# A change to a kernel

A Trainium2 kernel in raw Bass. Each change is traced through the code before it is run; then its result is given, and at the end why.

## The inputs

From the reference program:

~~~python
kernel_name = 'mk_gnn_ffn_d1_gnn_r16_c94e8f'
~~~

The reference program's inputs, by name, type and shape:

~~~text
x: float32 [3125, 768]
src: int32 [50000]
dst: int32 [50000]
L0_gnn_W1: float32 [768, 768]
L0_gnn_a_src1: float32 [8, 96]
L0_gnn_a_dst1: float32 [8, 96]
L0_gnn_b1: float32 [768]
L0_gnn_W2: float32 [768, 768]
L0_gnn_a_src2: float32 [1, 768]
L0_gnn_a_dst2: float32 [1, 768]
L0_gnn_b2: float32 [768]
L0_ffn_router_w: float32 [8, 768]
L0_ffn_probe_w: float32 [24, 768]
L0_ffn_router_emb: float32 [8, 24]
L0_ffn_fatigue: float32 [8]
L0_ffn_energy: float32 [8]
L0_ffn_w_fast1: float32 [8, 768, 192]
L0_ffn_w_slow1: float32 [8, 768, 192]
L0_ffn_h_fast1: float32 [8, 768, 192]
L0_ffn_m_gate1: float32 [8]
L0_ffn_b1: float32 [8, 192]
L0_ffn_w_fast2: float32 [8, 192, 768]
L0_ffn_w_slow2: float32 [8, 192, 768]
L0_ffn_h_fast2: float32 [8, 192, 768]
L0_ffn_m_gate2: float32 [8]
L0_ffn_b2: float32 [8, 768]
~~~

## The kernel

This version passes the check below. Parts that the changes do not touch are left out, as marked.

~~~python
import concourse.bass as bass
from concourse import mybir
from contextlib import ExitStack
P = 128
N, C, E = 3125, 768, 50000
NB = -(-N // P)
NP = NB * P
KC = C // P
NT = 392
EP = NT * P
RING = 14
UN = 14
BATCH = 7
AHEAD = 4
WIN = 64
WIN_BITS = 6
GUESS = 0x5f3759df
NW = NP // WIN
# ... lines 19 to 40 left out
US = 7
SCAN_AT = 8
STORES_BEFORE1 = 10
EARLY = 8
OPEN_AT1 = 15
HEADS = (8, 1)
ROW = 776
# ... lines 48 to 51 left out
NE, HID, DR = 8, 192, 24
EH = NE * HID
# ... lines 54 to 56 left out
SB = 5
XB = 4
RB = 7
PLACES = 4
TOP = 2
HB = HID - P
TILES = (TOP * NP + NE * (P - 1)) // P
TU = 3
RW = NE + DR + NE + 1
# ... lines 66 to 68 left out
f32, i32, u32, u16, bf16 = mybir.dt.float32, mybir.dt.int32, mybir.dt.uint32, mybir.dt.uint16, mybir.dt.bfloat16
ALU = mybir.AluOpType
ACT = mybir.ActivationFunctionType
AX = mybir.AxisListType.X
# ... lines 73 to 75 left out
        self.eng, self.sem, self.base, self.n = eng, sem, 0, 0
    def step(self, ins, hold=None):
        self.n += 1
        ins.then_inc(self.sem, 1)
        self.eng.wait_ge(self.sem, self.base + self.n)
        if hold:
            self.eng.sem_inc(hold, 1)
# ... lines 83 to 88 left out
def gnn_ffn(nc, io, out):
    with ExitStack() as ctx:
        def sb(name, shape, dt=f32):
            return ctx.enter_context(nc.sbuf_tensor(name, shape, dt))
        part_sems, parts_run = [], [0]
        ids = sorted(nc.free_semaphores)
        def sem(name):
            half = len(ids) // 2
            assert len(part_sems) < half
            part_sems.append(nc.alloc_semaphore(name=name, num=ids[parts_run[0] % 2 * half + len(part_sems)]))
            return part_sems[-1]
# ... lines 100 to 104 left out
        def dram(name, shape):
            return nc.dram_tensor(name, shape, f32).ap()
# ... lines 107 to 112 left out
        mid_norm = dram("mid_norm", (NP, C))
# ... lines 114 to 117 left out
        spare = big[:, KC * EH + NE * C:KC * NP]
        wg = sb("wg", [P, KC, C])
        ring = sb("ring", [P, 7 * ROW])
        edges = sb("edges", [P, 4 * NT * 8])
        w2b = edges[:, 4 * NT * 8 - NE * C:4 * NT * 8]
        work = sb("work", [P, 2 * ROW + 6 * C])
        at = [0]
        def part(n, of=work):
            at[0] += n
            assert at[0] <= of.shape[1]
            return of[:, at[0] - n:at[0]]
        raw = [part(ROW) for _ in range(2)]
# ... lines 130 to 145 left out
        iota_f = sb("iota_f", [P, P])
        ident = sb("ident", [P, P])
# ... lines 148 to 164 left out
        stats = sb("stats", [P, 12])
# ... lines 166 to 170 left out
        mid_stats = sb("mid_stats", [P, NB, 2])
        slot_idx = sb("slot_idx", [P, TOP, NB], i32)
        tile_exp = sb("tile_exp", [1, TILES + 1], i32)
        acc = ctx.enter_context(nc.psum_tensor("acc", [P, 4, 512], f32))
        tps = ctx.enter_context(nc.psum_tensor("tps", [P, 2, 512], f32))
        mps = ctx.enter_context(nc.psum_tensor("mps", [P, 2, 512], f32))
        narrow = [mps[:, sl % 2, sl // 2 * P:(sl // 2 + 1) * P] for sl in range(SB)]
        bank_user = (1, 3, 2, 2, 2)
        def blocks(eng, body, st=None, steps=0, first=0, last=NB):
# ... lines 180 to 189 left out
        def fives(eng, body, st=None, steps=0):
# ... lines 191 to 196 left out
        def pipelined(eng, stages, st=None, steps=0):
            deepest, turns = max(lag for _, lag in stages), NB // SB
            assert turns * SB == NB
            def place(turn, j):
# ... lines 201 to 214 left out
            for j in range(deepest):
                place(turns, j)
        def attention_weights(st, l, k, j, w, vec, prod):
            H = HEADS[l]
# ... lines 219 to 224 stand in the diff
                @block.sync
                def _(sp):
                    for dst, name in ((src_p, "src_p"), (src_t, "src_t"), (bend, "dst_last")):
                        sp.dma_start(dst[:, :], io[name]).then_inc(misc, 16)
# ... lines 229 to 239 left out
        def features():
            H = HEADS[0]
            L = "_f0"
            in_ld = [sem(f"in{j}" + L) for j in range(RB)]
            sq_in, sq_out, shift_ready, xn_ready, xT_ps, h_ready, lT_ps, lT_ready, al_ps, al_ready, tab_st, w_in, wa_done, chain_v = (
                sem(n + L) for n in ("sq_in", "sq_out", "shift", "xn", "xT_ps", "h", "lT_ps", "lT", "al_ps", "al", "tab_st", "w_in", "wa_done", "dve"))
# ... lines 246 to 248 left out
            has_ready, row_ps, row_copied, open_set, open_in, open_ps = (
                sem(n + L) for n in ("has", "row_ps", "row_copied", "open_set", "open_in", "open_ps"))
            low_in, low_done, low_st, zero_set, zero_st = (sem(n + L) for n in ("low_in", "low_done", "low_st", "zero_set", "zero_st"))
            def cutter(of):
                at = [0]
                def spot(n):
                    at[0] += n
                    assert at[0] <= of.shape[1], (at[0], of.shape)
                    return of[:, at[0] - n:at[0]]
                return spot
# ... lines 259 to 289 left out
                    def load(b):
                        sp.dma_start(rows[b % RB], io["x"][b * P:(b + 1) * P, :]).then_inc(in_ld[b % RB], 16)
# ... lines 292 to 467 left out
                    def transposes(b):
                        pe.wait_ge(xn_ready, b + 1)
                        if b >= 2:
                            pe.wait_ge(h_ready, b - 1)
                        for k in range(KC):
                            m = nc.tensor.transpose(banks[b % 2][:, k // 3, (k % 3) * P:(k % 3 + 1) * P],
                                                    xn[b % 3][:, k * P:(k + 1) * P], ident[:, :])
                        m.then_inc(xT_ps, 1)
# ... lines 476 to 555 left out
        def features_next():
            H = HEADS[0]
            L = "_f1"
# ... lines 559 to 569 left out
            unit_in, unit_hebb, unit_fast = ([sem(f"{n}{h}" + L) for h in range(EARLY)] for n in ("unit_in", "unit_hebb", "unit_fast"))
# ... lines 571 to 574 left out
            def part(name, j):
                return io[name][j:j + 1, :, :].rearrange("a p n -> (a p) n")
# ... lines 577 to 579 left out
                    def load(b):
                        sp.dma_start(rows[b % RB], agg_raw[b * P:(b + 1) * P, :]).then_inc(in_ld[b % RB], 16)
# ... lines 582 to 639 left out
                    def transposes(b):
                        pe.wait_ge(y_ready, b + 1)
                        if b >= 3:
                            pe.wait_ge(h_ready, b - 2)
                        for k in range(KC):
                            m = nc.tensor.transpose(banks[b % 3][:, k // 3, (k % 3) * P:(k % 3 + 1) * P],
                                                    y[b % 3][:, k * P:(k + 1) * P], ident[:, :])
                        m.then_inc(yT_ps, 1)
# ... lines 648 to 700 left out
        def products_scores_first():
            H = HEADS[0]
            L = "_p"
# ... lines 704 to 717 left out
            def spot(n):
                at[0] += n
                assert at[0] <= 3 * EW
                return edges[:, at[0] - n:at[0]]
# ... lines 722 to 956 left out
        def products_scores():
            L = "_q"
# ... lines 959 to 964 left out
            unit_in, unit_hebb, unit_fast, unit_st = ([sem(f"{n}{h}" + L) for h in range(US)] for n in ("unit_in", "unit_hebb", "unit_fast", "unit_st"))
# ... lines 966 to 972 left out
            def spot(n):
                at[0] += n
                assert at[0] <= edges.shape[1]
                return edges[:, at[0] - n:at[0]]
# ... lines 977 to 1004 left out
                    def part(name, j):
                        return io[name][EARLY + j:EARLY + j + 1, :, :].rearrange("a p n -> (a p) n")
# ... lines 1007 to 1026 left out
                    def load(j):
                        if j >= US:
                            sp.wait_ge(unit_st[j % US], j // US * 16)
                        sp.dma_start(unit[j % US], io["w_slow"][EARLY + j:EARLY + j + 1, :, :].rearrange("a p n -> (a p) n")).then_inc(unit_in[j % US], 16)
# ... lines 1031 to 1235 left out
        def aggregate():
            H = HEADS[0]
            L = "_a0"
# ... lines 1239 to 1248 left out
            with nc.Block() as block:
# ... lines 1250 to 1296 left out
                def _(pe):
# ... lines 1298 to 1337 left out
                    with pe.Fori(0, TURNS) as i:
                        pe.load(bits_reg, open_bits[0:1, ds(i, 1)])
                        bits = pe.snap(bits_reg[0], min_val=0, max_val=(1 << UN) - 1)
                        for k in range(0, UN, 2):
# ... lines 1342 to 1346 left out
                            with pe.Else():
                                bank = pe.snap(bank_reg, min_val=0, max_val=1)
# ... lines 1349 to 1357 left out
                def _(act):
                    def next_hot(q):
                        if q < NW:
                            if q >= 3:
                                act.wait_ge(open_mm, q - 1)
                            nc.scalar.activation(next_x[q % 2], hot_open[:, q * WIN:(q + 1) * WIN], ACT.Copy).then_inc(open_ready, 1)
                    act.sem_inc(flushed, 1)
# ... lines 1365 to 1367 left out
                    for b in range(NB):
# ... lines 1369 to 1379 left out
                        act.dma_start(agg_raw[b * P:(b + 1) * P, :], raw[b % 2]).then_inc(st_out[b % 2], 16)
                    for j in range(2):
                        act.wait_ge(st_out[j], 16 * ((NB + 1 - j) // 2))
        def aggregate_rows():
            L = "_a1"
            row_in = [sem(f"row_in{k}" + L) for k in range(RING)]
            hot_ready, open_ready, tile_mm, open_mm, ones_set, table_ready = (
                sem(n + L) for n in ("hot_ready", "open_hot", "tile_mm", "open_mm", "ones", "tile_table"))
# ... lines 1388 to 1394 stand in the diff
                    for j in range(2)]
            bias_ps, row_ps = acc[:, 2:4, 0:C // 2], mps[:, :, 0:C // 2]
            at = [0]
            def spot(n):
                at[0] += n
                assert at[0] <= edges.shape[1]
                return edges[:, at[0] - n:at[0]]
            ex, bias = spot(NT), spot(C)
            xs = [spot(C) for _ in range(XB)]
# ... lines 1404 to 1409 stand in the diff
                    nc.gpsimd.memset(zeros, 0.0).then_inc(zero_set, 1)
                    pool.wait_ge(ones_set, 1)
                    for t in range(NT):
# ... lines 1413 to 1415 left out
                        pool.indirect_dma_start(rows[k][:, 0:C], None, feat_tab[1],
                                                bass.IndirectOffsetOnAxis(ap=src_t[:, t:t + 1], axis=0)).then_inc(row_in[k], 16)
                @block.sync
                def _(sp):
# ... lines 1420 to 1436 stand in the diff
                    st = Steps(dve, chain_v)
                    def halves(x):
                        return x.rearrange("p (c n) -> p c n", c=2)
                    V.tensor_scalar_mul(neg_dst, dst_rel[:, :], -1.0)
                    V.tensor_scalar_mul(neg_ex, ex, -1.0).then_inc(table_ready, 1)
# ... lines 1442 to 1447 stand in the diff
                                dve.wait_ge(open_mm, q - 1)
                            V.tensor_scalar(next_x[q % 2], iota_f[:, 0:WIN], dst_open[:, q:q + 1], ex_open[:, q:q + 1],
                                            ALU.is_equal, ALU.mult).then_inc(open_ready, 1)
                    dve.sem_inc(flushed, 1)
                    next_hot(1)
# ... lines 1453 to 1464 stand in the diff
                            for c in range(WPB):
                                n = CHUNK + ZC if c == WPB - 1 else CHUNK
                                ins = V.tensor_copy(r[w * WIN:(w + 1) * WIN, c * CHUNK:c * CHUNK + n],
                                                    acc[c * WIN:(c + 1) * WIN, q % 2, 0:n])
                            ins.then_inc(flushed, 1)
                            next_hot(q + 3)
# ... lines 1471 to 1479 stand in the diff
                        st.step(V.tensor_scalar(guess, v.bitcast(i32), 1, None, ALU.logical_shift_right))
                        st.step(V.tensor_scalar(guess, guess, -1, GUESS, ALU.mult, ALU.add))
                        y = guess.bitcast(f32)
                        for _ in range(3):
# ... lines 1484 to 1493 stand in the diff
                        row = rows[k]
                        for c in range(WPB):
                            n = CHUNK + ZC if c == WPB - 1 else CHUNK
                            m = nc.tensor.matmul(acc[c * WIN:(c + 1) * WIN, bank, 0:n], hot, row[:, c * CHUNK:c * CHUNK + n],
# ... lines 1498 to 1502 left out
                    for c in range(WPB):
# ... lines 1504 to 1509 stand in the diff
                    pe.reg_mov(bank_reg, 0)
                    def added(i, k, bank):
# ... lines 1512 to 1514 left out
                        sums(onehot[:, k, :], k, bank, False).then_inc(tile_mm, 1)
                    def opened(b, k, bank):
# ... lines 1517 to 1522 stand in the diff
                            added(i, k, 1)
                        with pe.Else():
                            added(i, k, 0)
                        with pe.If(b1 > b0):
                            with pe.Fori(b0 + 1, b1 + 1) as b:
                                pe.reg_mov(bank_reg, b & 1)
                                bank = pe.snap(bank_reg, min_val=0, max_val=1)
# ... lines 1530 to 1533 left out
                    with pe.Fori(0, TURNS) as i:
                        pe.load(bits_reg, open_bits[0:1, ds(i, 1)])
                        bits = pe.snap(bits_reg[0], min_val=0, max_val=(1 << UN) - 1)
                        for k in range(0, UN, 2):
# ... lines 1538 to 1542 left out
                            with pe.Else():
                                bank = pe.snap(bank_reg, min_val=0, max_val=1)
                                with pe.If(bank > 0):
                                    added(i, k, 1)
                                    added(i, k + 1, 1)
# ... lines 1548 to 1555 stand in the diff
                    for i in range(TURNS):
                        for j in range(2):
# ... lines 1558 to 1560 left out
                            for k in range(BATCH):
                                ins = nc.scalar.activation(gaps[j][:, k, :], iota_f[:, 0:WIN], ACT.Abs,
                                                           bias=neg_dst[:, first + k:first + k + 1])
# ... lines 1564 to 1567 left out
                            for k in range(BATCH):
                                ins = nc.scalar.activation(onehot[:, j * BATCH + k, :], gaps[j][:, k, :], ACT.Relu,
                                                           bias=ex[:, first + k:first + k + 1],
                                                           scale=neg_ex[:, first + k:first + k + 1])
                            ins.then_inc(hot_ready, 1)
        slots = wgf[:, 0:3 * TILES].rearrange("p (c t) -> p c t", c=3)
# ... lines 1574 to 1587 stand in the diff
                    at[0] += n
                    assert at[0] <= of.shape[1], (at[0], of.shape)
# ... lines 1590 to 1599 stand in the diff
            nine = spot(4 * NE)
# ... lines 1601 to 1638 stand in the diff
                    sp.wait_ge(b1_in, 16)
                @block.gpsimd
                def _(pool):
                    st = Steps(pool, tick_p)
                    nc.gpsimd.iota(token, pattern=[[P, NB]], base=1, channel_multiplier=1, allow_small_or_imprecise_dtypes=True)
                    st.step(nc.gpsimd.memset(tri, 1.0))
# ... lines 1645 to 1810 stand in the diff
                    st.step(V.tensor_scalar_add(v1[2], v1[1], 1.0))
                    st.step(V.reciprocal(v1[2], v1[2]))
                    V.tensor_copy(gate[0], v1[2])
                    V.tensor_tensor(gate[1], v1[1], v1[2], ALU.mult)
                    dve.wait_ge(rank_ps, 1)
# ... lines 1816 to 1838 left out
                    for n in range(TOP * NB):
                        b, c = n // TOP, n % TOP
                        if n >= PLACES:
                            dve.wait_ge(place_used, n - PLACES + 1)
# ... lines 1843 to 1846 left out
                        ins.then_inc(place_ready, 1)
# ... lines 1848 to 1853 left out
                    dve.wait_ge(place_used, TOP * NB)
# ... lines 1855 to 1860 left out
        def experts():
            L = "_e"
            xT_ps, xT_ready, h_ps, h_used, hid_ready, hT_ps, hT_ready, y_ps, y_ready = (
                sem(n + L) for n in ("xT_ps", "xT_ready", "h_ps", "h_used", "hid", "hT_ps", "hT_ready", "y_ps", "y_ready"))
            x_in = [sem(f"x_in{k}" + L) for k in range(TU)]
            y_st = [[sem(f"y_st{c}{k}" + L) for k in range(TU)] for c in range(2)]
            chain_v, tick_v, y_free = sem("dve" + L), sem("tick_v" + L), sem("y_free" + L)
            W = HID + 1
            at = [0]
            def spot(n):
                at[0] += n
                assert at[0] <= 6 * C
                return edges[:, at[0] - n:at[0]]
# ... lines 1874 to 1913 left out
                    def transposes(t, k, turn):
                        pe.wait_ge(x_in[k], turn * 16 + 16)
                        pe.wait_ge(xT_ready, t + 1)
                        for c in range(KC):
                            m = nc.tensor.transpose(tps[:, c // 3, (c % 3) * P:(c % 3 + 1) * P],
                                                    x_rows[k][:, c * P:(c + 1) * P], ident[:, :])
                        m.then_inc(xT_ps, 1)
# ... lines 1921 to 2035 left out
    src, dst = np.asarray(inputs["src"]), np.asarray(inputs["dst"])
    src = np.concatenate([src, np.zeros(EP - E, src.dtype)])
    dst = np.concatenate([dst, np.full(EP - E, NP - 1, dst.dtype)])
# ... lines 2039 to 2053 left out
    for name, part in (("w_fast", "w_fast"), ("w_slow", "w_slow"), ("w_hebb", "h_fast")):
# ... lines 2055 to 2068 left out
    io = {k: nc.dram_tensor("in_" + k, a.shape, mybir.dt.from_np(a.dtype), kind="ExternalInput").ap()
          for k, a in arrays.items()}
# ... lines 2071 to 2074 left out
~~~

## The check

Each version is built for the chip and then run in the instruction-level simulator with its race detector on. The run must end, and the outputs must be finite and agree with the reference within bounds. A version can fail by a data race, a semaphore race, a deadlock, NaN or inf, wrong values, a read of memory that it has not written, or a refusal by the build. The simulator fills memory that was never written with NaN and refuses most reads of bytes that still belong to an earlier tile.

## Change 1, to the kernel above

~~~diff
--- before.py
+++ after.py
@@ -219,6 +219,12 @@
             st.step(nc.vector.tensor_tensor(prod, w, vec, ALU.mult))
             st.step(nc.vector.tensor_reduce(wa[:, ds(k, 1), j * H:(j + 1) * H].rearrange("p a h -> p (a h)"),
                                             prod.rearrange("p (h c) -> p h c", h=H), AX, ALU.add))
+        at[0] = 0
+        rw = part(KC * RW, spare).rearrange("p (k n) -> p k n", k=KC)
+        const8, gain = part(NE, spare), part(NE, spare)
+        logits = part(NB * RW, spare).rearrange("p (b n) -> p b n", b=NB)
+        KEPT = at[0]
+        assert KEPT + 2 * C <= spare.shape[1]
         def setup():
             misc, made = sem("setup_in"), sem("setup_pool")
             with nc.Block() as block:
@@ -1388,7 +1394,10 @@
             flushed, zero_set, batch_mm, apart = (sem(n + L) for n in ("flushed", "zero_set", "batch_mm", "apart"))
             chain_v, bias_in, norm_ready = (sem(n + L) for n in ("dve", "bias_in", "norm_ready"))
             x_in = [sem(f"x_in{j}" + L) for j in range(XB)]
-            norm_st = [sem(f"norm_st{j}" + L) for j in range(XB)]
+            norm_st, out_st = sem("norm_st" + L), [sem(f"out_st{j}" + L) for j in range(2)]
+            x_used, row_ready, xT_ps, xT_ready, lg_ps, lg_ready = (
+                sem(n + L) for n in ("x_used", "row", "xT_ps", "xT_ready", "lg_ps", "lg_ready"))
+            const_in, emb_ready, k_ps, k_ready = (sem(n + L) for n in ("const_in", "emb_ready", "k_ps", "k_ready"))
             guess = open_tile[:, :]
             neg_dst, neg_ex = big[:, 0:NT], big[:, NT:2 * NT]
             gaps = [big[:, 2 * NT + j * BATCH * WIN:2 * NT + (j + 1) * BATCH * WIN].rearrange("p (t n) -> p t n", t=BATCH)
@@ -1404,6 +1413,14 @@
             part = spot(1)
             rows = msg_rows + [spot(ROW) for _ in range(RING - len(msg_rows))]
             assert at[0] <= 2 * NT * 8
+            at[0] = 2 * NT * 8
+            emb_all, emb_tmp, emb8, probe, embT, fat, sq8 = (spot(n) for n in (NE * DR, NE * DR, DR, C, NE, NE, DR))
+            v9, half9 = spot(NE + 1), spot(NE + 1)
+            guess9 = spot(NE + 1).bitcast(i32)
+            emb_ps, probe_ps = mps[:, 0, 3 * P:3 * P + NE], mps[:, 1, 3 * P:3 * P + KC * NE]
+            nr, xT_flat = spare[:, KEPT:KEPT + C], spare[:, KEPT + C:KEPT + 2 * C]
+            xTs = xT_flat.rearrange("p (k n) -> p k n", k=KC)
+            lg_place = tps[:, 0, 3 * P:3 * P + RW]
             with nc.Block() as block:
                 @block.gpsimd
                 def _(pool):
@@ -1420,17 +1437,29 @@
                     sp.dma_start(bias, io["b2g"].partition_broadcast(P)).then_inc(bias_in, 16)
                     def load(b):
                         if b >= XB:
-                            sp.wait_ge(norm_st[b % XB], b // XB * 16)
+                            sp.wait_ge(x_used, b - XB + 1)
                         sp.dma_start(xs[b % XB], io["x"][b * P:(b + 1) * P, :]).then_inc(x_in[b % XB], 16)
+                    for dst, src in ((emb_all, io["emb"].rearrange("a b -> (a b)").partition_broadcast(P)),
+                                     (emb8[0:NE, :], io["emb"]), (probe[0:DR, :], io["probe_w"]),
+                                     (fat, io["fatigue"].partition_broadcast(P)), (const8, io["energy"].partition_broadcast(P)),
+                                     (rw[:, :, 0:NE + DR], io["route_wT"].rearrange("(k p) n -> p k n", p=P))):
+                        sp.dma_start(dst, src).then_inc(const_in, 16)
                     for b in range(XB - 2):
                         load(b)
                     for b in range(NB):
                         if b + XB - 2 < NB:
                             load(b + XB - 2)
-                        sp.wait_ge(norm_ready, b + 1)
-                        sp.dma_start(mid_norm[b * P:(b + 1) * P, :], xs[b % XB]).then_inc(norm_st[b % XB], 16)
-                    for j in range(XB):
-                        sp.wait_ge(norm_st[j], 16 * ((NB - 1 - j) // XB + 1))
+                        sp.wait_ge(row_ready, b + 1)
+                        for c in range(2):
+                            half = raw[b % 2][:, c * (C // 2):(c + 1) * (C // 2)]
+                            sp.dma_start(out[c][b * P:(b + 1) * P, :], half).then_inc(out_st[b % 2], 16)
+                            if b == 0:
+                                sp.dma_start(out[c][NP:NP + P, :], half).then_inc(out_st[0], 16)
+                        sp.wait_ge(norm_ready, 2 * b + 4)
+                        sp.dma_start(mid_norm[b * P:(b + 1) * P, :], nr).then_inc(norm_st, 16)
+                    sp.wait_ge(norm_st, 16 * NB)
+                    for j in range(2):
+                        sp.wait_ge(out_st[j], 32 * ((NB + 1 - j) // 2) + 32 * (j == 0))
                 @block.vector
                 def _(dve):
                     V = nc.vector
@@ -1442,6 +1471,9 @@
                     for k in range(RING):
                         ins = V.memset(rows[k][:, C:ROW], 1.0)
                     ins.then_inc(ones_set, 1)
+                    V.memset(xT_flat, 0.0).then_inc(xT_ready, 4)
+                    V.memset(nr, 0.0).then_inc(norm_ready, 2)
+                    dve.sem_inc(lg_ready, 6)
                     def next_hot(q):
                         if q < NW:
                             if q >= 3:
@@ -1453,12 +1485,46 @@
                     next_hot(2)
                     dve.wait_ge(bias_in, 16)
                     st.step(V.tensor_copy(bias_ps, halves(bias)))
+                    def constants():
+                        V.memset(rw[:, :, RW - 1:RW], 1.0 / C)
+                        V.memset(v9[:, NE:NE + 1], 1.0)
+                        dve.wait_ge(const_in, 16 * 6)
+                        V.tensor_tensor(sq8[0:NE, :], emb8[0:NE, :], emb8[0:NE, :], ALU.mult)
+                        st.step(V.tensor_tensor(emb_tmp, emb_all, emb_all, ALU.mult))
+                        V.tensor_reduce(v9[0:NE, NE:NE + 1], sq8[0:NE, :], AX, ALU.add)
+                        st.step(V.tensor_reduce(v9[:, 0:NE], emb_tmp.rearrange("p (e d) -> p e d", e=NE), AX, ALU.add))
+                        st.step(V.tensor_scalar(guess9, v9.bitcast(i32), 1, None, ALU.logical_shift_right))
+                        st.step(V.tensor_scalar(guess9, guess9, -1, GUESS, ALU.mult, ALU.add))
+                        y = guess9.bitcast(f32)
+                        for _ in range(3):
+                            st.step(V.tensor_tensor(half9, y, v9, ALU.mult))
+                            st.step(V.tensor_tensor(half9, half9, y, ALU.mult))
+                            st.step(V.tensor_scalar(half9, half9, -0.5, 1.5, ALU.mult, ALU.add))
+                            st.step(V.tensor_tensor(y, y, half9, ALU.mult))
+                        st.step(V.tensor_tensor(v9, v9, y, ALU.mult))
+                        st.step(V.tensor_scalar_max(half9[0:NE, 0:1], v9[0:NE, NE:NE + 1], 1e-12))
+                        st.step(V.reciprocal(half9[0:NE, 0:1], half9[0:NE, 0:1]))
+                        V.tensor_scalar(emb8[0:NE, :], emb8[0:NE, :], half9[0:NE, 0:1], 0.02, ALU.mult, ALU.mult).then_inc(emb_ready, 1)
+                        V.tensor_scalar(gain, v9[:, 0:NE], 0.02, 0.02, ALU.mult, ALU.add)
+                        st.step(V.tensor_scalar(fat, fat, -0.1, None, ALU.mult))
+                        st.step(V.scalar_tensor_tensor(const8, const8, 0.1, fat, ALU.mult, ALU.add))
+                        dve.wait_ge(k_ps, 1)
+                        V.tensor_copy(embT[0:DR, :], emb_ps[0:DR, :]).then_inc(emb_ready, 1)
+                        dve.wait_ge(k_ps, 2)
+                        V.tensor_copy(rw[:, :, NE + DR:RW - 1], probe_ps.rearrange("p (k e) -> p k e", k=KC)).then_inc(k_ready, 1)
+                    def turned(b):
+                        dve.wait_ge(xT_ps, b + 2)
+                        V.tensor_copy(xT_flat.rearrange("p (a n) -> p a n", a=2), tps[:, :, 0:3 * P]).then_inc(xT_ready, 2)
+                    def logits_out(b):
+                        dve.wait_ge(lg_ps, b + 3)
+                        V.tensor_copy(logits[:, b, :], lg_place).then_inc(lg_ready, 2)
                     def summed(b):
                         x, r, z, s = xs[b % XB], raw[b % 2], raw[b % 2][:, C:C + 1], mid_stats[:, b, :]
                         dve.wait_ge(x_in[b % XB], b // XB * 16 + 16)
-                        if b > 0:
-                            dve.wait_ge(norm_ready, b)
-                        st.step(V.tensor_tensor(row_ps, halves(x), bias_ps, ALU.add))
+                        st.step(V.tensor_tensor(row_ps, halves(x), bias_ps, ALU.add), x_used)
+                        dve.wait_ge(norm_ready, 2 * b + 2)
+                        if b >= 2:
+                            dve.wait_ge(out_st[b % 2], 32 * (b // 2) + 32 * (b % 2 == 0))
                         for w in range(WPB):
                             q = b * WPB + w
                             dve.wait_ge(open_mm, q + 2)
@@ -1471,9 +1537,11 @@
                         dve.wait_ge(flushed, (b + 1) * WPB + 1)
                         st.step(V.tensor_scalar_add(z, z, 1e-16))
                         st.step(V.reciprocal(z, z))
-                        st.step(V.scalar_tensor_tensor(row_ps, halves(r[:, 0:C]), z, row_ps, ALU.mult, ALU.add))
-                        V.bn_stats(stats[:, 0:6], row_ps[:, 0, :])
-                        st.step(V.bn_stats(stats[:, 6:12], row_ps[:, 1, :]))
+                        st.step(V.scalar_tensor_tensor(halves(r[:, 0:C]), halves(r[:, 0:C]), z, row_ps, ALU.mult, ALU.add), row_ready)
+                        if b > 0:
+                            turned(b - 1)
+                        V.bn_stats(stats[:, 0:6], r[:, 0:C // 2])
+                        st.step(V.bn_stats(stats[:, 6:12], r[:, C // 2:C]))
                         st.step(V.bn_aggr(s, stats[:, :]))
                         v = s[:, 1:2]
                         st.step(V.tensor_scalar_add(v, v, LN_EPS))
@@ -1484,10 +1552,18 @@
                             st.step(V.scalar_tensor_tensor(part, y, v, y, ALU.mult, ALU.mult))
                             st.step(V.tensor_scalar(part, part, -0.5, 1.5, ALU.mult, ALU.add))
                             st.step(V.tensor_tensor(y, y, part, ALU.mult))
-                        V.tensor_tensor(v, v, y, ALU.mult)
-                        V.tensor_scalar(halves(x), row_ps, s[:, 0:1], y, ALU.subtract, ALU.mult).then_inc(norm_ready, 1)
+                        dve.wait_ge(xT_ps, b + 1)
+                        if b > 0:
+                            dve.wait_ge(norm_st, 16 * b)
+                        V.tensor_scalar(nr, r[:, 0:C], s[:, 0:1], y, ALU.subtract, ALU.mult).then_inc(norm_ready, 2)
+                        if b > 1:
+                            logits_out(b - 2)
+                    constants()
                     for b in range(NB):
                         summed(b)
+                    turned(NB - 1)
+                    logits_out(NB - 2)
+                    logits_out(NB - 1)
                 @block.tensor
                 def _(pe):
                     def sums(hot, k, bank, start):
@@ -1504,6 +1580,25 @@
                         m = nc.tensor.matmul(acc[c * WIN:(c + 1) * WIN, 0, 0:CHUNK + ZC], zeros[:, 0:WIN], zeros, start=True, stop=True,
                                              skip_group_check=True)
                     m.then_inc(open_mm, 1)
+                    pe.wait_ge(emb_ready, 1)
+                    nc.tensor.transpose(emb_ps[0:DR, :], emb8[0:NE, :], ident[0:NE, 0:NE]).then_inc(k_ps, 1)
+                    pe.wait_ge(emb_ready, 2)
+                    for k in range(KC):
+                        m = nc.tensor.matmul(probe_ps[:, k * NE:(k + 1) * NE], probe[0:DR, k * P:(k + 1) * P], embT[0:DR, :],
+                                             start=True, stop=True)
+                    m.then_inc(k_ps, 1)
+                    pe.wait_ge(k_ready, 1)
+                    def router(q):
+                        pe.wait_ge(xT_ready, q)
+                        pe.wait_ge(lg_ready, q)
+                        for k in range(KC):
+                            m = nc.tensor.matmul(lg_place, xTs[:, k, :], rw[:, k, :], start=(k == 0), stop=(k == KC - 1))
+                        m.then_inc(lg_ps, 1)
+                    def transposes(q):
+                        pe.wait_ge(norm_ready, q)
+                        for k in range(KC):
+                            m = nc.tensor.transpose(tps[:, k // 3, (k % 3) * P:(k % 3 + 1) * P], nr[:, k * P:(k + 1) * P], ident[:, :])
+                        m.then_inc(xT_ps, 1)
                     bits_reg = [pe.alloc_register("bits1")]
                     regs = [pe.alloc_register(f"open1_{j}") for j in range(3)]
                     bank_reg = pe.alloc_register("bank1")
@@ -1517,6 +1612,9 @@
                         pe.wait_ge(open_ready, b)
                         pe.wait_ge(flushed, b)
                         sums(next_x[bank], k, bank, True).then_inc(open_mm, 1)
+                        if bank == 0:
+                            router(b)
+                            transposes(b)
                     def single(i, k, b0, b1):
                         bank = pe.snap(bank_reg, min_val=0, max_val=1)
                         with pe.If(bank > 0):
@@ -1548,8 +1646,13 @@
                                 with pe.Else():
                                     added(i, k, 0)
                                     added(i, k + 1, 0)
-                    nc.tensor.matmul(tps[0:32, 0, 0:1], iota_f[:, 0:32], iota_f[:, 0:1], start=True, stop=True,
+                    nc.tensor.matmul(tps[0:32, 1, 400:401], iota_f[:, 0:32], iota_f[:, 0:1], start=True, stop=True,
                                      skip_group_check=True).then_inc(open_mm, 1)
+                    router(NW)
+                    transposes(NW)
+                    router(NW + 2)
+                    transposes(NW + 2)
+                    router(NW + 4)
                 @block.scalar
                 def _(act):
                     act.wait_ge(table_ready, 1)
@@ -1574,14 +1677,9 @@
         b1_all = wgf[:, 200:200 + EH]
         def route():
             L = "_r"
-            mid_ready, mid_st = sem("mid_ready" + L), [sem(f"mid_st{j}" + L) for j in range(RB)]
-            const_in, in_ld, unit_in = sem("const_in" + L), [sem(f"in{j}" + L) for j in range(RB)], sem("unit_in" + L)
-            xT_ps, xT_ready, rt_ps, rt_ready = (sem(n + L) for n in ("xT_ps", "xT_ready", "rt_ps", "rt_ready"))
-            chain_v, k_ready, k_ps = (sem(n + L) for n in ("dve", "k_ready", "k_ps"))
-            g_sq, g_rt, g_d, g_e, sel_ready, rank_ps, emb_sq, emb_rt, emb_ready = (
-                sem(n + L) for n in ("g_sq", "g_rt", "g_d", "g_e", "sel", "rank_ps", "emb_sq", "emb_rt", "emb_ready"))
-            tri_set, tick_p, b1_in, lT_ps, lT_ready, place_ready, place_used, place_done = (
-                sem(n + L) for n in ("tri_set", "tick_p", "b1_in", "lT_ps", "lT_ready", "place", "place_used", "place_done"))
+            unit_in, chain_v = sem("unit_in" + L), sem("dve" + L)
+            g_sq, g_rt, g_d, g_e, sel_ready, rank_ps = (sem(n + L) for n in ("g_sq", "g_rt", "g_d", "g_e", "sel", "rank_ps"))
+            tri_set, tick_p, b1_in, place_ready, place_used = (sem(n + L) for n in ("tri_set", "tick_p", "b1_in", "place", "place_used"))
             def cutter(of):
                 at = [0]
                 def spot(n):
@@ -1590,10 +1688,6 @@
                     return of[:, at[0] - n:at[0]]
                 return spot
             spot = cutter(edges[:, 0:4 * NT * 8 - NE * C])
-            emb_all, emb_tmp, emb8, probe, embT = spot(NE * DR), spot(NE * DR), spot(DR), spot(C), spot(NE)
-            fat, norm8, n8, const8, gain = spot(NE), spot(NE), spot(8), spot(NE), spot(NE)
-            rw = spot(KC * RW).rearrange("p (k n) -> p k n", k=KC)
-            logits = spot(NB * RW).rearrange("p (b n) -> p b n", b=NB)
             v3 = [spot(NB * NE).rearrange("p (b n) -> p b n", b=NB) for _ in range(5)]
             v1 = [spot(NB) for _ in range(5)]
             idx = spot(NB * NE).bitcast(u32).rearrange("p (b n) -> p b n", b=NB)
@@ -1601,38 +1695,19 @@
             token, gate = spot(NB), [spot(NB) for _ in range(TOP)]
             slot_lo, slot_hi = ([spot(NB) for _ in range(TOP)] for _ in range(2))
             sqp = spot(NB * DR).rearrange("p (b n) -> p b n", b=NB)
-            rows, xs, featx = cutter(ring), cutter(work), cutter(spare)
-            nrm, xTs = [rows(C) for _ in range(RB)], [featx(C).rearrange("p (k n) -> p k n", k=KC) for _ in range(SB)]
+            xs = cutter(work)
             tri, ones = xs(P), xs(P)
-            logits_T = [xs(P)[0:RW, :] for _ in range(2)]
             hot_lo, hot_hi = [xs(P) for _ in range(PLACES)], [xs(2 * TILES) for _ in range(PLACES)]
             texp, tcmp = xs(TILES + 1), xs(TILES * NE)
-            banks, places = [acc[:, 0:2, :], acc[:, 2:4, :]], [mps[:, j, 0:RW] for j in range(2)]
-            places_T = [tps[0:RW, j, 0:P] for j in range(2)]
             slots_ps = tps[:, 0, 0:2 * TILES]
-            emb_ps, probe_ps = mps[:, 0, 3 * P:3 * P + NE], mps[:, 1, 3 * P:3 * P + KC * NE]
             with nc.Block() as block:
                 @block.sync
                 def _(sp):
-                    def load(b):
-                        sp.dma_start(nrm[b % RB], mid_norm[b * P:(b + 1) * P, :]).then_inc(in_ld[b % RB], 16)
                     def unit(j):
                         place, at = (big, j) if j < W1_UNITS + NE else (w2b, j - W1_UNITS - NE)
                         sp.dma_start(place[:, at * C:(at + 1) * C],
                                      unit_sum[j:j + 1, :, :].rearrange("a p n -> (a p) n")).then_inc(unit_in, 16)
-                    load(0)
-                    load(1)
-                    for dst, src in ((emb_all, io["emb"].rearrange("a b -> (a b)").partition_broadcast(P)),
-                                     (emb8[0:NE, :], io["emb"]), (probe[0:DR, :], io["probe_w"]),
-                                     (fat, io["fatigue"].partition_broadcast(P)), (const8, io["energy"].partition_broadcast(P)),
-                                     (rw[:, :, 0:NE + DR], io["route_wT"].rearrange("(k p) n -> p k n", p=P))):
-                        sp.dma_start(dst, src).then_inc(const_in, 16)
-                    for b in range(2, RB):
-                        load(b)
                     sp.dma_start(b1_all, io["b1"].partition_broadcast(P)).then_inc(b1_in, 16)
-                    for b in range(RB, NB):
-                        sp.wait_ge(mid_st[b % RB], b // RB * 32 + 32 * (b % RB == 0))
-                        load(b)
                     for j in range(UNITS):
                         unit(j)
                     sp.wait_ge(unit_in, 16 * UNITS)
@@ -1645,166 +1720,51 @@
                     nc.gpsimd.affine_select(out=tri, in_=tri, compare_op=ALU.is_gt, fill=0.0, base=0,
                                             pattern=[[1, P]], channel_multiplier=-1)
                     nc.gpsimd.memset(ones, 1.0).then_inc(tri_set, 1)
-                    pool.wait_ge(const_in, 16 * 6)
-                    nc.gpsimd.memset(rw[:, :, RW - 1:RW], 1.0 / C).then_inc(tri_set, 1)
                 @block.tensor
                 def _(pe):
-                    def transposes(b):
-                        pe.wait_ge(in_ld[b % RB], b // RB * 16 + 16)
-                        if b >= 2:
-                            pe.wait_ge(xT_ready, b - 1)
-                        for k in range(KC):
-                            m = nc.tensor.transpose(banks[b % 2][:, k // 3, (k % 3) * P:(k % 3 + 1) * P],
-                                                    nrm[b % RB][:, k * P:(k + 1) * P], ident[:, :])
-                        m.then_inc(xT_ps, 1)
-                    def router(b):
-                        pe.wait_ge(xT_ready, b + 1)
-                        if b >= 2:
-                            pe.wait_ge(lT_ready, b - 1)
-                        for k in range(KC):
-                            m = nc.tensor.matmul(places_T[b % 2], rw[:, k, :], xTs[b % SB][:, k, :], start=(k == 0), stop=(k == KC - 1))
-                        m.then_inc(lT_ps, 1)
-                    def router_back(b):
-                        pe.wait_ge(lT_ready, b + 1)
-                        if b >= 2:
-                            pe.wait_ge(rt_ready, b - 1)
-                        nc.tensor.transpose(places[b % 2], logits_T[b % 2], ident[0:RW, 0:RW]).then_inc(rt_ps, 1)
-                    transposes(0)
-                    transposes(1)
-                    pe.wait_ge(emb_ready, 1)
-                    nc.tensor.transpose(emb_ps[0:DR, :], emb8[0:NE, :], ident[0:NE, 0:NE]).then_inc(k_ps, 1)
-                    pe.wait_ge(emb_ready, 2)
-                    for k in range(KC):
-                        m = nc.tensor.matmul(probe_ps[:, k * NE:(k + 1) * NE], probe[0:DR, k * P:(k + 1) * P], embT[0:DR, :],
-                                             start=True, stop=True)
-                    m.then_inc(k_ps, 1)
-                    pe.wait_ge(k_ready, 1)
-                    pe.wait_ge(tri_set, 2)
-                    for b in range(NB):
-                        router(b)
-                        if b + 2 < NB:
-                            transposes(b + 2)
-                        if b > 0:
-                            router_back(b - 1)
-                    router_back(NB - 1)
-                    pe.wait_ge(sel_ready, NB // SB)
-                    pe.wait_ge(rt_ready, NB)
+                    pe.wait_ge(tri_set, 1)
+                    pe.wait_ge(sel_ready, 1)
                     nc.tensor.matmul(mps[:, 0, 0:NB * NE], tri, v3[4].rearrange("p b n -> p (b n)"), start=True, stop=True)
                     nc.tensor.matmul(mps[:, 1, 0:NB * NE], ones, v3[4].rearrange("p b n -> p (b n)"), start=True,
                                      stop=True).then_inc(rank_ps, 1)
-                    pe.wait_ge(lT_ready, NB)
                     for n in range(TOP * NB):
                         pe.wait_ge(place_ready, n + 1)
                         nc.tensor.matmul(slots_ps, hot_lo[n % PLACES], hot_hi[n % PLACES], start=(n == 0),
                                          stop=(n == TOP * NB - 1)).then_inc(place_used, 1)
                 @block.scalar
                 def _(act):
-                    act.wait_ge(emb_sq, 1)
-                    nc.scalar.activation(norm8, norm8, ACT.Sqrt)
-                    nc.scalar.activation(n8[0:NE, 0:1], n8[0:NE, 0:1], ACT.Sqrt).then_inc(emb_rt, 1)
-                    def rows_out(b):
-                        act.wait_ge(xT_ps, b + 1)
-                        if b >= SB:
-                            act.wait_ge(lT_ps, b - SB + 1)
-                        nc.scalar.activation(xTs[b % SB].rearrange("p (a k) n -> p a (k n)", a=2), banks[b % 2][:, :, 0:3 * P],
-                                             ACT.Copy).then_inc(xT_ready, 1)
-                    def router_turned(b):
-                        act.wait_ge(lT_ps, b + 1)
-                        if b >= 2:
-                            act.wait_ge(rt_ps, b - 1)
-                        nc.scalar.activation(logits_T[b % 2], places_T[b % 2], ACT.Copy).then_inc(lT_ready, 1)
-                    def router_out(b):
-                        act.wait_ge(rt_ps, b + 1)
-                        nc.scalar.activation(logits[:, b:b + 1, :].rearrange("p a n -> p (a n)"), places[b % 2],
-                                             ACT.Copy).then_inc(rt_ready, 1)
-                    def probe_norms(g):
-                        act.wait_ge(g_sq, g + 1)
-                        v = v1[0][:, g * SB:(g + 1) * SB]
-                        nc.scalar.activation(v, v, ACT.Sqrt).then_inc(g_rt, 1)
-                    def middle(b):
-                        nc.scalar.activation(nrm[b % RB], nrm[b % RB], ACT.Identity, bias=mid_stats[:, b, 0:1],
-                                             scale=mid_stats[:, b, 1:2]).then_inc(mid_ready, 1)
-                    def middle_out(b):
-                        act.wait_ge(mid_ready, b + 1)
-                        for c in range(2):
-                            act.dma_start(out[c][b * P:(b + 1) * P, :], nrm[b % RB][:, c * (C // 2):(c + 1) * (C // 2)]
-                                          ).then_inc(mid_st[b % RB], 16)
-                    for b in range(2):
-                        rows_out(b)
-                        middle(b)
-                    for b in range(NB):
-                        router_turned(b)
-                        if b + 2 < NB:
-                            rows_out(b + 2)
-                            middle(b + 2)
-                        middle_out(b)
-                        if b == 0:
-                            for c in range(2):
-                                act.dma_start(out[c][NP:NP + P, :], nrm[0][:, c * (C // 2):(c + 1) * (C // 2)]).then_inc(mid_st[0], 16)
-                        if b > 0:
-                            router_out(b - 1)
-                        if b > SB and b % SB == 1:
-                            probe_norms(b // SB - 1)
-                    router_out(NB - 1)
-                    probe_norms(NB // SB - 1)
+                    act.wait_ge(g_sq, 1)
+                    nc.scalar.activation(v1[0], v1[0], ACT.Sqrt).then_inc(g_rt, 1)
                     act.wait_ge(g_d, 1)
                     nc.scalar.activation(v1[1], v1[1], ACT.Exp).then_inc(g_e, 1)
-                    for j in range(RB):
-                        act.wait_ge(mid_st[j], 32 * ((NB - 1 - j) // RB + 1 + (j == 0)))
                 @block.vector
                 def _(dve):
                     st = Steps(dve, chain_v)
                     V = nc.vector
-                    dve.wait_ge(const_in, 16 * 6)
-                    st.step(V.tensor_tensor(emb_tmp, emb_all, emb_all, ALU.mult))
-                    V.tensor_reduce(norm8, emb_tmp.rearrange("p (e d) -> p e d", e=NE), AX, ALU.add)
-                    st.step(V.tensor_tensor(sqp[0:NE, 0, :], emb8[0:NE, :], emb8[0:NE, :], ALU.mult))
-                    V.tensor_reduce(n8[0:NE, 0:1], sqp[0:NE, 0, :], AX, ALU.add).then_inc(emb_sq, 1)
-                    st.step(V.tensor_scalar(fat, fat, -0.1, None, ALU.mult))
-                    st.step(V.scalar_tensor_tensor(const8, const8, 0.1, fat, ALU.mult, ALU.add))
-                    dve.wait_ge(emb_rt, 1)
-                    V.tensor_scalar(gain, norm8, 0.02, 0.02, ALU.mult, ALU.add)
-                    st.step(V.tensor_scalar_max(n8[0:NE, 0:1], n8[0:NE, 0:1], 1e-12))
-                    st.step(V.reciprocal(n8[0:NE, 0:1], n8[0:NE, 0:1]))
-                    V.tensor_scalar(emb8[0:NE, :], emb8[0:NE, :], n8[0:NE, 0:1], 0.02, ALU.mult, ALU.mult).then_inc(emb_ready, 1)
-                    dve.wait_ge(k_ps, 1)
-                    V.tensor_copy(embT[0:DR, :], emb_ps[0:DR, :]).then_inc(emb_ready, 1)
-                    dve.wait_ge(k_ps, 2)
-                    V.tensor_copy(rw[:, :, NE + DR:RW - 1], probe_ps.rearrange("p (k e) -> p k e", k=KC)).then_inc(k_ready, 1)
                     wide = lambda v, n: v.unsqueeze(2).to_broadcast([P, n, NE])
                     row = lambda v, n: v.unsqueeze(1).to_broadcast([P, n, NE])
-                    def squares(g):
-                        own = slice(g * SB, (g + 1) * SB)
-                        pr = logits[:, own, NE:NE + DR]
-                        dve.wait_ge(rt_ready, (g + 1) * SB)
-                        st.step(V.tensor_tensor(sqp[:, own, :], pr, pr, ALU.mult))
-                        V.tensor_reduce(v1[0][:, own], sqp[:, own, :], AX, ALU.add).then_inc(g_sq, 1)
-                        st.step(V.tensor_tensor(v3[0][:, own, :], logits[:, own, 0:NE], row(const8, SB), ALU.add))
-                        st.step(V.tensor_tensor(v3[1][:, own, :], row(gain, SB), wide(logits[:, own, RW - 1], SB), ALU.mult))
-                        st.step(V.tensor_tensor(v3[0][:, own, :], v3[0][:, own, :], v3[1][:, own, :], ALU.add))
-                    def chosen(g):
-                        own = slice(g * SB, (g + 1) * SB)
-                        dve.wait_ge(g_rt, g + 1)
-                        st.step(V.tensor_scalar_max(v1[0][:, own], v1[0][:, own], 1e-12))
-                        st.step(V.reciprocal(v1[0][:, own], v1[0][:, own]))
-                        st.step(V.tensor_tensor(v3[1][:, own, :], logits[:, own, NE + DR:RW - 1], wide(v1[0][:, own], SB), ALU.mult))
-                        st.step(V.tensor_tensor(v3[0][:, own, :], v3[0][:, own, :], v3[1][:, own, :], ALU.add))
-                        for b in range(g * SB, (g + 1) * SB):
-                            ins = V.max(v3[2][:, b, :], v3[0][:, b, :])
-                        st.step(ins)
-                        for b in range(g * SB, (g + 1) * SB):
-                            ins = V.max_index(idx[:, b, :], v3[2][:, b, :], v3[0][:, b, :])
-                        st.step(ins)
-                        st.step(V.tensor_copy(v3[3][:, own, :], idx[:, own, :]))
-                        for c in range(TOP):
-                            ins = V.tensor_tensor(v3[c][:, own, :], row(iota_f[:, 0:NE], SB), wide(v3[3][:, own, c], SB), ALU.is_equal)
-                        st.step(ins)
-                        V.tensor_tensor(v3[4][:, own, :], v3[0][:, own, :], v3[1][:, own, :], ALU.add).then_inc(sel_ready, 1)
-                    for g in range(NB // SB):
-                        if g > 0:
-                            chosen(g - 1)
-                        squares(g)
-                    chosen(NB // SB - 1)
+                    pr = logits[:, :, NE:NE + DR]
+                    st.step(V.tensor_tensor(sqp, pr, pr, ALU.mult))
+                    V.tensor_reduce(v1[0], sqp, AX, ALU.add).then_inc(g_sq, 1)
+                    V.tensor_tensor(v3[0], logits[:, :, 0:NE], row(const8, NB), ALU.add)
+                    st.step(V.tensor_tensor(v3[1], row(gain, NB), wide(logits[:, :, RW - 1], NB), ALU.mult))
+                    st.step(V.tensor_tensor(v3[0], v3[0], v3[1], ALU.add))
+                    dve.wait_ge(g_rt, 1)
+                    st.step(V.tensor_scalar_max(v1[0], v1[0], 1e-12))
+                    st.step(V.reciprocal(v1[0], v1[0]))
+                    st.step(V.tensor_tensor(v3[1], logits[:, :, NE + DR:RW - 1], wide(v1[0], NB), ALU.mult))
+                    st.step(V.tensor_tensor(v3[0], v3[0], v3[1], ALU.add))
+                    for b in range(NB):
+                        ins = V.max(v3[2][:, b, :], v3[0][:, b, :])
+                    st.step(ins)
+                    for b in range(NB):
+                        ins = V.max_index(idx[:, b, :], v3[2][:, b, :], v3[0][:, b, :])
+                    st.step(ins)
+                    st.step(V.tensor_copy(v3[3], idx))
+                    for c in range(TOP):
+                        ins = V.tensor_tensor(v3[c], row(iota_f[:, 0:NE], NB), wide(v3[3][:, :, c], NB), ALU.is_equal)
+                    st.step(ins)
+                    V.tensor_tensor(v3[4], v3[0], v3[1], ALU.add).then_inc(sel_ready, 1)
                     V.tensor_tensor(v1[1], v3[2][:, :, 1], v3[2][:, :, 0], ALU.subtract).then_inc(g_d, 1)
                     st.step(V.memset(v1[4], 1.0))
                     dve.wait_ge(g_e, 1)
~~~

### Trace

1. Hunks in order.
 - Top level: `rw`, `const8`, `gain`, `logits` are cut from `spare`; `KEPT` marks the end.
 - `aggregate_rows` names: new semaphores; embedding scratch in `edges` from 2*NT*8; `emb_ps`/`probe_ps` in `mps`; `nr`, `xT_flat` in `spare`; `lg_place` in `tps` bank 0.
 - sync: constants loaded, `x_used` gates loads, `out` stored from `raw`, `mid_norm` from `nr`.
 - vector: seeded counts, `constants`, `turned`, `logits_out`, and the row result goes to `raw`.
 - tensor: embedding work, `router`/`transposes` at even windows, a moved final matmul, a tail.
 - `route`: loads, transposes and router removed; selection is done over all NB at once.

2. Space. `big` ends at KC*NP = 19200 and `spare` starts at 9216 + 6144 = 15360, so it is 3840 wide. `rw` 246, two of 8, `logits` 1025: KEPT = 1287, plus 1536 is 2823. `neg_dst`, `neg_ex` and `gaps` end near 2576. In `route`, `unit` fills at most 20*768 = 15360 of `big`, so `gain`, `const8` and `logits` survive. The edge scratch takes about 1243 of the upper half; what lived there earlier lies in left-out lines.

3. Constants. Six DMAs raise `const_in`, and `dve.wait_ge(const_in, 16 * 6)` asks for all. `rw` columns 0..31 come from the DMA, 32..39 from `probe_ps`, 40 from the memset: none unwritten. Could PE and DVE wait on each other here? `emb_ready` 1, `k_ps` 1, `emb_ready` 2, `k_ps` 2, `k_ready` 1 alternate, and `sp` issues the constants before any `x_used` wait. `emb_ps` is in bank 0 and `probe_ps` in bank 1, and `row_ps` is written after `k_ready`. Closed.

4. Counts. NB = 25, NW = 50, two windows per block. Seeds: `xT_ready` 4, `norm_ready` 2, `lg_ready` 6. After block b: `norm_ready` 2b+4; after `turned(b)`, `xT_ready` 2b+6; after `logits_out(b)`, `lg_ready` 2b+8. Call m at window 2m transposes block m-2 and routes block m-3. First: window 2 needs 2, 2 and 2, all seeded, and works on zeroed `nr` and `xT_flat`. Window 4 needs `norm_ready` 4, block 0. Window 6's router needs `xT_ready` 6, `turned(0)`. The tail calls give blocks 23 and 24 to transposes and 22, 23, 24 to the router; `router(54)` needs `turned(24)` = 54 and `logits_out(23)` = 54. All blocks are covered.

5. Deadlock? In `summed(b)` the flush of window 2b+1 needs `open_mm` 2b+3, raised inside `opened(2b+2)` before its router. That router needs `turned(b-2)` and `logits_out(b-3)`, both in `summed(b-1)`; its transposes need block b-1. Then `turned(b-1)`, the `xT_ps` wait b+1 before `nr`, and `logits_out(b-2)` are met by that same call. In `summed(24)`, window 49 needs `open_mm` 51 = 1 + 49 + the final matmul, and call 25 is the tail's `transposes(50)`. No cycle.

6. Stores. `out_st[0]` gets 64 from block 0, and block 2 waits for 32*1 + 32 = 64; block 3 waits for 32. Finals are 32*13 + 32 and 32*12, matching 13 even and 12 odd blocks. `norm_st` has one DMA in flight, since `nr` is rewritten only after 16*b. `x_used` is raised after the step's completion wait, so loads into `xs` are ordered.

7. Vector hazards. `nr`'s write is not a step; the next block waits `norm_ready` 2(b+1)+2 = 2b+4 before touching the row and its statistics. The preceding `row_ps` write was last read by a stepped instruction. The in-place scale of `r` uses identical patterns, with one PSUM input. Closed.

8. `tps` bank 0. `lg_place` spans 384..424 beside transposes at 0..383. The Trainium skill's PSUM page says a TensorE write and a VectorE read of the same bank and quadrant collide even at disjoint columns, so ordering by bank is needed. Does `transposes(2(b+3))`, right after `router(2(b+3))`, overlap `logits_out(b)`? That copy comes in `summed(b+2)` after `dve.wait_ge(xT_ps, b + 3)`, so those transposes are over; the next router needs `lg_ready` 2b+8. `turned(b)` is closed by the next router's `xT_ready` 2b+6.

9. `tps` bank 1. The moved matmul writes `tps[0:32, 1, 400:401]` with no wait of its own. Which DVE reads of bank 1 can be open then? Before it PE ran `transposes(48)`, call 24, block 22. `turned(22)` reads `tps[:, :, 0:3 * P]`, both banks and all partitions, in `summed(23)`, after the flush of window 47 and three more steps.
 What holds the matmul back? `opened(49)` waits `flushed` 49, raised by that flush of window 47, and `open_ready` 49, raised after window 46. Both precede `turned(22)`. `router(48)` and `transposes(48)` wait for 48 of `xT_ready`, `lg_ready` and `norm_ready`, all raised before `turned(22)`; the gates in `added` concern gathered rows and ACT's one-hots. `router(50)`, which does wait for `turned(22)` through `xT_ready` 50, comes after the matmul. So the final matmul is unordered with `turned(22)`.

10. Can they meet in time? Window 49 holds nodes 3136..3199, beyond N = 3125, so it takes only the padding edges: 392*128 - 50000 = 176, about two tiles. PE reaches the matmul soon after the same flush from which DVE needs three steps and the long copy. Column 400 is outside 0..383, so no value changes, but bank 1 and quadrant 0 are shared.

11. `route`. `pr`, the gains and the scores use stepped results; ACT's two calls are gated by `g_sq` and `g_d`; `sel_ready` 1 and `tri_set` 1 are each raised once. The removed semaphores' waits go with their blocks. Shapes with n = NB agree.

12. Weighing: counts, space and values close. The one open place is the final matmul against `turned(22)` in `tps` bank 1, present on every input though its overlap depends on timing. The forecast is a PSUM bank conflict; the reservation is that disjoint columns would pass a detector that looks at bytes alone.

Verdict before the run: it fails with a data race (chance of passing: 42 in 100).

### Result

The version failed with a data race.

~~~text
PsumBankConflict: PSUM bank conflict (core 0): PE WRITE(tps) and the earlier DVE READ(tps) both use PSUM bank 5, partitions 0-31, and nothing orders them: the earlier instruction is DVE instruction #2381 and engine PE is only synchronized with DVE instructions through #2377.
Prior Instruction I-13361 : DVE TensorCopy out=[dt.float32@big_set+17415:[[19200, 128], [1, 768]]] in=[dt.float32@tps_set:[[1024, 128], [512, 2], [1, 384]]]  update:S[xT_ready_a1]+=2
Current Instruction I-14793 :  PE Matmult out=[dt.float32@tps_set+912:[[1024, 32], [1, 1]]] in=[dt.float32@iota_f_set:[[128, 128], [1, 1]], dt.float32@iota_f_set:[[128, 128], [1, 32]]] start_tensor_calc=True stop_tensor_calc=True tile_size=(128, 32) tile_position=(0, 0)  update:S[open_mm_a1]++1
~~~

## Trying a fix

Step 9 found this: PE's write at `tps_set+912` is column 400 of `tps` bank 1, PSUM bank 5; DVE #2381, beyond #2377, is the `turned(22)` copy. PE must wait for `xT_ready` 50 before that matmul, since `router(NW)` asks for it too late.

~~~diff
--- before.py
+++ after.py
@@ -1647,4 +1647,5 @@
                                     added(i, k, 0)
                                     added(i, k + 1, 0)
+                    pe.wait_ge(xT_ready, NW)
                     nc.tensor.matmul(tps[0:32, 1, 400:401], iota_f[:, 0:32], iota_f[:, 0:1], start=True, stop=True,
                                      skip_group_check=True).then_inc(open_mm, 1)
~~~

`turned(22)` brings `xT_ready` to 50. It needs only `open_mm` 49 and `xT_ps` 24, both raised by `opened(48)`, so the new wait closes no cycle. `turned(23)` needs `xT_ps` 25, raised after the matmul, so its read and its increment are ordered. What remains is a fault hidden in block 24 or in `route`, such as `logits_out(24)`, which only the block's end orders before its readers. Chance of passing: 86 in 100.

The patched version passed the check.

The patched version passed, so the run confirms that waiting for `xT_ready` 50 orders the pair and adds no deadlock; it was not run on a chip. The patch cures the fault. It gives up only the matmul's overlap with `turned(22)`. Placing the matmul after `router(NW)` would also order it. "It needs only `open_mm` 49 and `xT_ps` 24" is true of PE's counts alone: `summed(23)` also waits for `x_in`, `norm_ready` and `out_st`.

## Why change 1 failed

The deciding rule is in the Trainium skill's PSUM page: a TensorE write and a VectorE read of one bank and quadrant collide even at disjoint columns. Before the change, no printed DVE read of `tps` stood in that part, so the matmul there needed no wait of its own. If the two overlap on a chip, the page gives `PSUM_COLLISION` and mostly wrong reads; not run.

The trace in hindsight. Step 9 decided it, and it holds.

Step 2 is false in one figure: "`gaps` end near 2576". The slices give 2*392 + 2*7*64 = 1680, and nothing rests on the error.

The result settles step 12's reservation that disjoint columns might pass: the checker goes by bank and partitions. Step 10's closeness in time was an estimate, which the message did not need, since it reports missing order. Step 2 leaned on left-out lines for the earlier tenants of `edges` and for the unit count, and step 9 for the remaining gates on gathered rows. The patched version showed no second fault.

To carry over. When a change brings a PE write and a DVE access into one PSUM bank and quadrant, check that some wait, direct or through a chain, orders each such pair, even where their columns are disjoint.
